# Moving the parameter loads to the sync queue under split semaphores, starting the projection matmuls earlier, and shifting the fast path's evacuation chunks

A Trainium2 kernel in raw Bass, reviewed for correctness before it was run.

## The reference

~~~python
import numpy as np
import jax
import jax.numpy as jnp
def _softmax(x, axis=-1):
    return jax.nn.softmax(x, axis=axis)
def _gelu(x):
    return jax.nn.gelu(x, approximate=True)
def _silu(x):
    return jax.nn.silu(x)
def _sigmoid(x):
    return jax.nn.sigmoid(x)
def _layernorm(x, axis=-1, eps=1e-5):
    m = jnp.mean(x, axis=axis, keepdims=True)
    v = jnp.var(x, axis=axis, keepdims=True)
    return (x - m) / jnp.sqrt(v + eps)
def _scatter_add(tgt, idx, src, axis=0):
    return tgt.at[idx].add(src)
def _segment_sum(src, seg, n):
    return jax.ops.segment_sum(src, seg, n)
kernel_name = 'mk_adj_resnorm_d1_adj_256_132656'
def setup_inputs(seed: int = 0):
    np.random.seed(seed)
    _w = jnp.asarray
    def _rec_inputs():
        import jax
        import jax.numpy as jnp
        _gk = jax.random.key(seed)
        x = -0.0005207 + 1.001 * jax.random.normal(jax.random.fold_in(_gk, 1), (8192, 256), jnp.float32)
        _w = (1.0 + jnp.arange(8192, dtype=jnp.float32)) ** -0.5
        _w = _w / _w.mean()
        _pij = jnp.clip(0.000488281 * _w[:, None] * _w[None, :], 0.0, 1.0)
        _a = jax.random.uniform(jax.random.fold_in(_gk, 2), (8192, 8192)) < _pij
        adj = _a.astype(jnp.int32)
        return x, adj
    x, adj = _rec_inputs()
    def _L0_gnn_setup():
        import jax, jax.numpy as jnp
        import numpy as np
        N, IN_DIM, OUT_DIM = (8192, 256, 256)
        NEG_INF = -1000000000.0
        key = jax.random.key(seed)
        k1, k2, k3, k4 = jax.random.split(key, 4)
        X = jax.random.normal(k1, (N, IN_DIM), dtype=jnp.float32)
        A = jax.random.randint(k2, (N, N), 0, 2).astype(jnp.int32)
        W_fc = jax.random.normal(k3, (IN_DIM, OUT_DIM), dtype=jnp.float32) * (1.0 / np.sqrt(IN_DIM))
        b_fc = jnp.zeros((OUT_DIM,), dtype=jnp.float32)
        w_att = jax.random.normal(k4, (2 * OUT_DIM,), dtype=jnp.float32) * (1.0 / np.sqrt(2 * OUT_DIM))
        b_att = jnp.zeros((), dtype=jnp.float32)
        return {'X': X, 'A': A, 'W_fc': W_fc, 'b_fc': b_fc, 'w_att': w_att, 'b_att': b_att}
    _L0_gnn_all = _L0_gnn_setup()
    _L0_gnn_in = {k: v for k, v in _L0_gnn_all.items() if k in ('W_fc', 'b_fc', 'w_att', 'b_att', )}
    del _L0_gnn_all
    return {
        "x": x,
        "adj": adj,
        "L0_gnn_W_fc": _L0_gnn_in["W_fc"],
        "L0_gnn_b_fc": _L0_gnn_in["b_fc"],
        "L0_gnn_w_att": _L0_gnn_in["w_att"],
        "L0_gnn_b_att": _L0_gnn_in["b_att"],
    }
def reference(x, adj, L0_gnn_W_fc, L0_gnn_b_fc, L0_gnn_w_att, L0_gnn_b_att):
    import jax
    import jax.numpy as jnp
    def _L0_gnn_ref(X, A, W_fc, b_fc, w_att, b_att):
        import jax, jax.numpy as jnp
        import numpy as np
        N, IN_DIM, OUT_DIM = (8192, 256, 256)
        NEG_INF = -1000000000.0
        H = X @ W_fc + b_fc
        d = H.shape[1]
        s_src = H @ w_att[:d]
        s_dst = H @ w_att[d:]
        scores = s_src[:, None] + s_dst[None, :] + b_att
        scores = jnp.where(A > 0, scores, jnp.float32(NEG_INF))
        alpha = jax.nn.softmax(scores, axis=1)
        return alpha @ H
    x = _layernorm(x + _L0_gnn_ref(x, adj, L0_gnn_W_fc, L0_gnn_b_fc, L0_gnn_w_att, L0_gnn_b_att), axis=-1)
    return x
_drawn_inputs = setup_inputs
def setup_inputs(seed=0):
    import zlib
    import numpy as np
    out = dict(_drawn_inputs(seed))
    spreads = {'L0_gnn_b_fc': (0.0, 0.1)}
    factors = {}
    for name, (base, spread) in spreads.items():
        noise = np.random.default_rng([zlib.crc32(name.encode()), seed]).standard_normal(out[name].shape)
        drawn = base * np.exp(spread * noise) if base else spread * noise
        out[name] = jnp.asarray(drawn.astype(out[name].dtype))
    for name, factor in factors.items():
        out[name] = (out[name] * factor).astype(out[name].dtype)
    return out
~~~

## The kernel before

This version passed the check below.

~~~python
from contextlib import ExitStack
import numpy as np
import concourse.bass as bass
from concourse import mybir
F32 = mybir.dt.float32
F16 = mybir.dt.float16
I32 = mybir.dt.int32
ALU = mybir.AluOpType
ACT = mybir.ActivationFunctionType
AX = mybir.AxisListType
P = 128
N = 8192
D = 256
KH = D // P
NT = N // P
JT = 4
IT = 4
GW = IT * P
NG = NT // IT
NC = NT // JT
CW = JT * GW
XB = 8
XT = NT // XB
XW = KH * XT * P
RAW = 4
MSK = 8
XR = 3
HSHIFT = 4
SLOT = 260
C_DST, C_SRC, C_ONE = D, D + 1, D + 2
EPS = 1e-5
NEG_INF = -1.0e9
HI_SCALE = 2.0 ** 9
LO_STEP = 2.0 ** 11
RANGE_MAX = 8.0
NORM2_MAX = 63.0 ** 2
SCORE_MAX = 1.0e6
L_CHUNK, NUM_CHUNK, DEN_CHUNK, B_CHUNK, C_CHUNK = 9, 10, 5, 14, 15
V_PRE = 6
V_SETUP = 1 + IT + 1
V_CHUNK = 1 + JT + 3 + JT
V_END = 1 + IT
V_GROUP = V_SETUP + 2 * NC * V_CHUNK + V_END
def build(nc, x, xT, adjT, W, b_fc, w_att, b_att, out):
    with ExitStack() as ctx:
        def sb(name, shape, dt=F32):
            return ctx.enter_context(nc.sbuf_tensor(name, shape, dt))
        def sem(name):
            return ctx.enter_context(nc.semaphore(name))
        slots = sb("slots", [P, (NT + HSHIFT) * SLOT])
        Hx = slots[:, :].rearrange("p (t c) -> p t c", c=SLOT)
        G = slots[:, :].bitcast(F16).rearrange("p (t c) -> p t c", c=2 * SLOT)
        x_ring = sb("x_ring", [P, XR * XW])
        lo_src = x_ring[:, 0:2 * JT * D].rearrange("p (s t d) -> p s t d", s=2, t=JT)
        rows = x_ring[:, 2 * JT * D:].rearrange("p (b t d) -> p b t d", b=4, t=IT)
        num, xm, xp, y = (rows[:, b, :, :] for b in range(4))
        raw = sb("raw", [P, RAW * CW], I32)
        mask = sb("mask", [P, MSK * CW], F16)
        work = mask[:, :].bitcast(F32).rearrange("p (s w) -> p s w", w=CW)
        Wx = sb("Wx", [P, KH, D + 2])
        bx = sb("bx", [P, D + 2])
        watt = sb("watt", [P, 2 * D])
        batt = sb("batt", [P, 1])
        ones = sb("ones", [P, P])
        ident = sb("ident", [P, P])
        norm2 = sb("norm2", [P, NT])
        Hsum = sb("Hsum", [P, 2, D])
        meanH = sb("meanH", [P, D])
        part = sb("part", [P, 5])
        full = sb("full", [P, 5])
        limit = sb("limit", [P, 5])
        within = sb("within", [P, 5])
        least = sb("least", [P, 1])
        flag = sb("flag", [P, 1], I32)
        shift = sb("shift", [P, 1])
        step_bias = sb("step_bias", [P, 1])
        e = sb("e", [P, NT])
        e_hi = sb("e_hi", [P, NT])
        e_lo = sb("e_lo", [P, NT])
        den_part = sb("den_part", [P, 2, GW])
        den_sum = sb("den_sum", [P, GW])
        lo = sb("lo", [P, IT, D])
        den = sb("den", [P, IT])
        empty = sb("empty", [P, IT])
        rden = sb("rden", [P, IT])
        xg = sb("xg", [P, 2, IT, D])
        stats = sb("stats", [P, IT, 6])
        mv = sb("mv", [P, IT, 2])
        var = sb("var", [P, IT])
        rstd = sb("rstd", [P, IT])
        mhalf = sb("mhalf", [P, IT])
        outg = sb("outg", [P, 2, IT, D])
        junk = outg[:, :, :, :].rearrange("p a t d -> p (a t) d")
        square = junk[:, 6:8, :]
        banks = ctx.enter_context(nc.psum_tensor("banks", [P, 8, 512], F32))
        wx_in = sem("wx_in")
        x_in = [sem(f"x_in{i}") for i in range(XR)]
        raw_in = [sem(f"raw_in{i}") for i in range(RAW)]
        const_set = sem("const_set")
        wx_set = sem("wx_set")
        h_mm = sem("h_mm")
        h_set = sem("h_set")
        sq_set = sem("sq_set")
        hs_set = sem("hs_set")
        mean_mm = sem("mean_mm")
        mean_set = sem("mean_set")
        part_set = sem("part_set")
        full_set = sem("full_set")
        v_pre = sem("v_pre")
        e_set = sem("e_set")
        es_set = sem("es_set")
        seen = sem("seen")
        hi_set = sem("hi_set")
        losrc_set = sem("losrc_set")
        g_set = sem("g_set")
        mask_set = sem("mask_set")
        mm_done = sem("mm_done")
        den_step = sem("den_step")
        dsum_set = sem("dsum_set")
        den_mm = sem("den_mm")
        lo_set = sem("lo_set")
        num_set = sem("num_set")
        small = sem("small")
        x_load = [sem("x_load0"), sem("x_load1")]
        xm_set = sem("xm_set")
        xp_set = sem("xp_set")
        y_set = sem("y_set")
        st_set = sem("st_set")
        mv_set = sem("mv_set")
        var_set = sem("var_set")
        rstd_set = sem("rstd_set")
        out_set = sem("out_set")
        stored = [sem("stored0"), sem("stored1")]
        v_step = sem("v_step")
        src_mm = sem("src_mm")
        max_set = sem("max_set")
        p_set = sem("p_set")
        p_mm = sem("p_mm")
        x_rows = x.rearrange("(g t p) d -> g p t d", t=IT, p=P)
        out_rows = out.rearrange("(g t p) d -> g p t d", t=IT, p=P)
        def load_chunk(sp, n, slot):
            return sp.dma_start(raw[:, slot * CW:(slot + 1) * CW], adjT[n, :, :])
        def raw_slot(c):
            s = c % RAW
            return raw[:, s * CW:(s + 1) * CW]
        def mask_slot(c):
            s = c % MSK
            return mask[:, s * CW:(s + 1) * CW]
        def wait_reg(eng, semaphore, value):
            eng.wait_ge(semaphore, value)
            eng.sem_inc(seen, 1)
        block = ctx.enter_context(nc.Block())
        @block.sync
        def _(sp):
            for i in range(XR):
                sp.dma_start(x_ring[:, i * XW:(i + 1) * XW], xT[i, :, :]).then_inc(x_in[i], 16)
            for i in range(XR, XB):
                sp.wait_ge(h_mm, XT * (i - XR + 1))
                sp.dma_start(x_ring[:, (i % XR) * XW:(i % XR + 1) * XW], xT[i, :, :]).then_inc(x_in[i % XR], 16)
            for c in range(RAW):
                load_chunk(sp, c, c).then_inc(raw_in[c], 16)
            def group(q, par):
                g = 2 * q + par
                first = isinstance(q, int) and q == 0
                for c in range(NC):
                    if not (first and par == 0 and c < RAW):
                        sp.wait_ge(mask_set, NC * g + c - RAW + 1)
                        load_chunk(sp, NC * g + c, c % RAW).then_inc(raw_in[c % RAW], 16)
                    if c == 6 and not first:
                        store(q - 1, par)
                    if c == 8:
                        if not first:
                            sp.wait_ge(xp_set, IT * (g - 1))
                        sp.dma_start(xg[:, par, :, :], x_rows[g, :, :, :]).then_inc(x_load[par], 16)
            def store(q, par):
                sp.wait_ge(out_set, IT * (2 * q + par + 1))
                sp.dma_start(out_rows[2 * q + par, :, :, :], outg[:, par, :, :]).then_inc(stored[par], 16)
            def fast():
                for par in range(2):
                    group(0, par)
                with sp.Fori(1, NG // 2) as q:
                    for par in range(2):
                        group(q, par)
                for par in range(2):
                    store(NG // 2 - 1, par)
                for par in range(2):
                    sp.wait_ge(stored[par], 16 * (NG // 2))
            def general():
                with sp.Fori(0, NG) as g:
                    sp.dma_start(xg[:, 0, :, :], x_rows[g, :, :, :]).then_inc(x_load[0], 16)
                    for s in range(2 * NC):
                        sp.wait_ge(v_step, g * V_GROUP + V_SETUP + s * V_CHUNK + 1)
                        if s < NC - RAW:
                            n = NC * g + s + RAW
                        elif s < 2 * NC - RAW:
                            n = NC * g + (s + RAW - NC)
                        else:
                            n = NC * g + NC + (s + RAW - 2 * NC)
                        load_chunk(sp, n, s % RAW).then_inc(raw_in[s % RAW], 16)
                    sp.wait_ge(v_step, (g + 1) * V_GROUP)
                    sp.dma_start(out_rows[g, :, :, :], outg[:, 0, :, :]).then_inc(stored[0], 16)
                    wait_reg(sp, stored[0], 16 * (g + 1))
                for s in range(RAW):
                    sp.wait_ge(raw_in[s], 16 * (2 * NC // RAW * NG + 1))
            sp.wait_ge(v_pre, V_PRE)
            with sp.If(sp.value_load(flag[0:1, 0:1], min_val=0, max_val=1) != 0):
                fast()
            with sp.Else():
                general()
        @block.gpsimd
        def _(pool):
            nc.gpsimd.memset(ones[:, :], 1.0).then_inc(const_set, 1)
            nc.gpsimd.memset(ident[:, :], 0.0).then_inc(const_set, 1)
            nc.gpsimd.memset(step_bias[:, :], -100.0).then_inc(const_set, 1)
            nc.gpsimd.memset(mhalf[:, :], -0.5).then_inc(const_set, 1)
            nc.gpsimd.memset(Hx[:, :, C_ONE], 1.0).then_inc(const_set, 1)
            nc.gpsimd.memset(limit[:, 0:1], RANGE_MAX).then_inc(const_set, 1)
            nc.gpsimd.memset(limit[:, 2:3], NORM2_MAX).then_inc(const_set, 1)
            nc.gpsimd.memset(limit[:, 1:2], SCORE_MAX).then_inc(const_set, 1)
            nc.gpsimd.memset(limit[:, 3:5], SCORE_MAX).then_inc(const_set, 1)
            pool.wait_ge(const_set, 2)
            nc.gpsimd.affine_select(out=ident[:, :], in_=ident[:, :], compare_op=ALU.not_equal, fill=1.0,
                                    base=0, pattern=[[-1, P]], channel_multiplier=1).then_inc(const_set, 1)
            for t in range(1, NT):
                pool.wait_ge(h_set, t + 1)
                a = Hx[:, HSHIFT, 0:D] if t == 1 else Hsum[:, t % 2, :]
                if t > 1:
                    pool.wait_ge(hs_set, t - 1)
                nc.gpsimd.tensor_tensor(Hsum[:, (t + 1) % 2, :], a, Hx[:, t + HSHIFT, 0:D], ALU.add).then_inc(hs_set, 1)
            pool.wait_ge(part_set, 5)
            nc.gpsimd.partition_all_reduce(full[:, :], part[:, :], P, bass_reduce_max()).then_inc(full_set, 1)
            def rstd_of(mv_count):
                wait_reg(pool, mv_set, IT * mv_count)
                nc.gpsimd.tensor_scalar(var[:, :], mv[:, :, 1], EPS, None, ALU.add).then_inc(var_set, 1)
                pool.wait_ge(var_set, mv_count)
                nc.gpsimd.tensor_tensor(rstd[:, :], var[:, :], mhalf[:, :], ALU.pow).then_inc(rstd_set, 1)
            def finish(q, par):
                h = 2 * q + par
                start = isinstance(q, int) and q == 0 and par == 0
                pool.wait_ge(small, 3 * h + 2)
                pool.wait_ge(x_load[par], 16 * (q + 1))
                for t in range(IT):
                    if not start:
                        wait_reg(pool, xp_set, IT * h)
                    nc.gpsimd.tensor_scalar(xm[:, t, :], meanH[:, :], empty[:, t:t + 1], 1.0, ALU.mult, ALU.mult)\
                      .then_inc(xm_set, 1)
                for t in range(IT):
                    pool.wait_ge(xm_set, IT * h + t + 1)
                    if not start:
                        pool.wait_ge(y_set, IT * h)
                    nc.gpsimd.tensor_tensor(xp[:, t, :], xm[:, t, :], xg[:, par, t, :], ALU.add).then_inc(xp_set, 1)
                rstd_of(h + 1)
            def fast():
                pool.wait_ge(es_set, 1)
                for t in range(NT):
                    b = t // JT
                    if t % JT == 0 and b > 0:
                        pool.wait_ge(losrc_set, JT * b)
                        pool.wait_ge(hi_set, JT * b)
                    nc.gpsimd.tensor_scalar(G[:, t, 0:D], Hx[:, t + HSHIFT, 0:D], e_hi[:, t:t + 1], 1.0,
                                            ALU.mult, ALU.mult).then_inc(hi_set, 1)
                pool.wait_ge(mean_set, 1)
                finish(0, 0)
                with pool.Fori(1, NG // 2) as q:
                    finish(q - 1, 1)
                    finish(q, 0)
                finish(NG // 2 - 1, 1)
            def general():
                with pool.Fori(0, NG) as g:
                    wait_reg(pool, v_step, g * V_GROUP + V_SETUP + NC * V_CHUNK)
                    nc.gpsimd.partition_all_reduce(den_part[:, 1, :], den_part[:, 0, :], P, bass_reduce_max())\
                      .then_inc(max_set, 1)
                    rstd_of(g + 1)
            pool.wait_ge(v_pre, V_PRE)
            with pool.If(pool.value_load(flag[0:1, 0:1], min_val=0, max_val=1) != 0):
                fast()
            with pool.Else():
                general()
        @block.scalar
        def _(act):
            act.dma_start(Wx[:, :, 0:D], W.rearrange("(k p) o -> p k o", p=P)).then_inc(wx_in, 16)
            act.dma_start(watt[:, :], w_att.to_broadcast([P, 2 * D])).then_inc(wx_in, 16)
            act.dma_start(bx[:, 0:D], b_fc.to_broadcast([P, D])).then_inc(wx_in, 16)
            act.dma_start(batt[:, :], b_att.to_broadcast([P, 1])).then_inc(wx_in, 16)
            for t in range(NT):
                act.wait_ge(h_set, t + 1)
                if t >= 2:
                    act.wait_ge(sq_set, t - 1)
                nc.scalar.activation(square[:, t % 2, :], Hx[:, t + HSHIFT, 0:D], ACT.Square,
                                     accum_out=norm2[:, t:t + 1]).then_inc(sq_set, 1)
            act.wait_ge(v_pre, 1)
            nc.scalar.activation(e[:, :], Hx[:, HSHIFT:, C_DST], ACT.Exp, bias=shift[:, 0:1]).then_inc(e_set, 1)
            act.wait_ge(mean_mm, 1)
            nc.scalar.activation(meanH[:, :], banks[:, 4, 0:D], ACT.Copy, scale=1.0 / N).then_inc(mean_set, 1)
            def group(q, par):
                g = 2 * q + par
                zero = isinstance(q, int) and q == 0
                first = zero and par == 0
                for c in range(NC):
                    act.wait_ge(raw_in[c % RAW], 16 * (NC // RAW * g + c // RAW + 1))
                    if not (first and c < MSK):
                        act.wait_ge(mm_done, NC * g + c - MSK + 1)
                        act.wait_ge(den_step, JT * (NC * g + c - MSK + 1))
                    nc.scalar.activation(mask_slot(c), raw_slot(c), ACT.Sigmoid, bias=step_bias[:, 0:1],
                                         scale=200.0).then_inc(mask_set, 1)
                    if first:
                        if c >= 2:
                            act.wait_ge(g_set, c - 1)
                        for t in range(JT * c, JT * (c + 1)):
                            nc.scalar.activation(lo_src[:, c % 2, t % JT, :], Hx[:, t + HSHIFT, 0:D], ACT.Copy,
                                                 scale=e_lo[:, t:t + 1]).then_inc(losrc_set, 1)
                    if c == L_CHUNK and not first:
                        lo_out(q if par else q - 1, 1 - par)
            def lo_out(q, par):
                h = 2 * q + par
                act.wait_ge(mm_done, NC * (h + 1))
                if not (isinstance(q, int) and q == 0 and par == 0):
                    act.wait_ge(num_set, h)
                for t in range(IT):
                    nc.scalar.activation(lo[:, t, :], banks[:, IT * par + t, D:2 * D], ACT.Copy,
                                         scale=1.0 / LO_STEP).then_inc(lo_set, 1)
            def fast():
                act.wait_ge(const_set, 10)
                act.wait_ge(es_set, 2)
                for par in range(2):
                    group(0, par)
                with act.Fori(1, NG // 2) as q:
                    for par in range(2):
                        group(q, par)
                lo_out(NG // 2 - 1, 1)
            def general():
                with act.Fori(0, NG) as g:
                    for c in range(NC):
                        act.wait_ge(v_step, g * V_GROUP + V_SETUP + (NC + c + 1) * V_CHUNK)
                        if c:
                            act.wait_ge(p_mm, NC * g + c)
                        nc.scalar.activation(work[:, 3, :], work[:, 2, :], ACT.Exp).then_inc(p_set, 1)
            act.wait_ge(v_pre, V_PRE)
            with act.If(act.value_load(flag[0:1, 0:1], min_val=0, max_val=1) != 0):
                fast()
            with act.Else():
                general()
        @block.vector
        def _(dve):
            dve.wait_ge(wx_in, 64)
            for k in range(KH):
                for col in range(2):
                    half = watt[:, (1 - col) * D:(2 - col) * D]
                    nc.vector.tensor_tensor_reduce(out=junk[:, 2 * k + col, :], in0=Wx[:, k, 0:D], in1=half, scale=1.0,
                                                   scalar=0.0, op0=ALU.mult, op1=ALU.add,
                                                   accum_out=Wx[:, k, D + col:D + col + 1]).then_inc(wx_set, 1)
            for col in range(2):
                half = watt[:, (1 - col) * D:(2 - col) * D]
                nc.vector.tensor_tensor_reduce(out=junk[:, 4 + col, :], in0=bx[:, 0:D], in1=half, scale=1.0,
                                               scalar=0.0, op0=ALU.mult, op1=ALU.add,
                                               accum_out=bx[:, D + col:D + col + 1]).then_inc(wx_set, 1)
            dve.wait_ge(wx_set, 6)
            for t in range(NT):
                dve.wait_ge(h_mm, t + 1)
                nc.vector.tensor_tensor(Hx[:, t + HSHIFT, 0:D + 2], banks[:, t % 8, 0:D + 2], bx[:, :], ALU.add)\
                  .then_inc(h_set, 1)
            dve.wait_ge(h_set, NT)
            s_dst = Hx[:, HSHIFT:, C_DST]
            nc.vector.tensor_reduce(part[:, 0:1], s_dst, AX.X, ALU.max).then_inc(part_set, 1)
            nc.vector.tensor_reduce(part[:, 1:2], s_dst, AX.X, ALU.min, negate=True).then_inc(part_set, 1)
            nc.vector.tensor_reduce(part[:, 3:4], Hx[:, HSHIFT:, C_SRC], AX.X, ALU.max,
                                    apply_absolute_value=True).then_inc(part_set, 1)
            nc.vector.tensor_reduce(part[:, 4:5], batt[:, :], AX.X, ALU.max,
                                    apply_absolute_value=True).then_inc(part_set, 1)
            dve.wait_ge(sq_set, NT)
            nc.vector.tensor_reduce(part[:, 2:3], norm2[:, :], AX.X, ALU.max).then_inc(part_set, 1)
            dve.wait_ge(full_set, 1)
            nc.vector.tensor_scalar(shift[:, :], full[:, 0:1], -1.0, None, ALU.mult).then_inc(v_pre, 1)
            nc.vector.tensor_tensor(within[:, 0:1], full[:, 0:1], full[:, 1:2], ALU.add).then_inc(v_pre, 1)
            nc.vector.tensor_reduce(within[:, 1:2], full[:, 0:1], AX.X, ALU.max, apply_absolute_value=True).then_inc(v_pre, 1)
            dve.wait_ge(const_set, 10)
            dve.wait_ge(v_pre, 3)
            nc.vector.tensor_tensor(within[:, 2:5], full[:, 2:5], limit[:, 2:5], ALU.is_le).then_inc(v_pre, 1)
            nc.vector.tensor_tensor(within[:, 0:2], within[:, 0:2], limit[:, 0:2], ALU.is_le).then_inc(v_pre, 1)
            dve.wait_ge(v_pre, 5)
            nc.vector.tensor_reduce(flag[:, :], within[:, :], AX.X, ALU.min).then_inc(v_pre, 1)
            dve.wait_ge(e_set, 1)
            nc.vector.tensor_scalar(e_hi[:, :], e[:, :], HI_SCALE, None, ALU.mult).then_inc(es_set, 1)
            nc.vector.tensor_scalar(e_lo[:, :], e[:, :], HI_SCALE * LO_STEP, None, ALU.mult).then_inc(es_set, 1)
            def moments(count):
                for t in range(IT):
                    dve.wait_ge(y_set, count + t + 1)
                    nc.vector.bn_stats(stats[:, t, :], y[:, t, :]).then_inc(st_set, 1)
                for t in range(IT):
                    wait_reg(dve, st_set, count + t + 1)
                    nc.vector.bn_aggr(mv[:, t, :], stats[:, t, :]).then_inc(mv_set, 1)
            def group(q, par):
                g = 2 * q + par
                zero = isinstance(q, int) and q == 0
                first = zero and par == 0
                prev = (q if par else q - 1, 1 - par)
                for c in range(NC):
                    if first:
                        dve.wait_ge(hi_set, JT * (c + 1))
                        dve.wait_ge(losrc_set, JT * (c + 1))
                        tiles = slice(JT * c, JT * (c + 1))
                        nc.vector.scalar_tensor_tensor(out=G[:, tiles, D:2 * D], in0=G[:, tiles, 0:D], scalar=-LO_STEP,
                                                       in1=lo_src[:, c % 2, :, :], op0=ALU.mult, op1=ALU.add)\
                          .then_inc(g_set, 1)
                    dve.wait_ge(mask_set, NC * g + c + 1)
                    for t in range(JT):
                        k = JT * c + t
                        m = mask_slot(c)[:, t * GW:(t + 1) * GW]
                        acc = den_part[:, k % 2, :]
                        if k < 2:
                            if not first:
                                dve.wait_ge(dsum_set, g)
                            nc.vector.tensor_scalar(acc, m, e[:, k:k + 1], None, ALU.mult).then_inc(den_step, 1)
                        else:
                            dve.wait_ge(den_step, NT * g + k - 1)
                            nc.vector.scalar_tensor_tensor(out=acc, in0=m, scalar=e[:, k:k + 1], in1=acc,
                                                           op0=ALU.mult, op1=ALU.add).then_inc(den_step, 1)
                    if not first:
                        if c == NUM_CHUNK:
                            numerators(*prev)
                        if c == B_CHUNK:
                            denominators(*prev)
                            residual(*prev)
                        if c == C_CHUNK:
                            normalise(*prev)
                dve.wait_ge(den_step, NT * (g + 1))
                if not first:
                    dve.wait_ge(den_mm, g)
                nc.vector.tensor_tensor(den_sum[:, :], den_part[:, 0, :], den_part[:, 1, :], ALU.add)\
                  .then_inc(dsum_set, 1)
            def numerators(q, par):
                h = 2 * q + par
                start = isinstance(q, int) and q == 0 and par == 0
                own = banks[:, IT * par:IT * (par + 1), :]
                dve.wait_ge(lo_set, IT * (h + 1))
                if not start:
                    dve.wait_ge(y_set, IT * h)
                nc.vector.tensor_tensor(num[:, :, :], own[:, :, 0:D], lo[:, :, :], ALU.add).then_inc(num_set, 1)
            def denominators(q, par):
                h = 2 * q + par
                start = isinstance(q, int) and q == 0 and par == 0
                own = banks[:, IT * par:IT * (par + 1), :]
                dve.wait_ge(den_mm, h + 1)
                nc.vector.tensor_scalar(den[:, :], own[:, :, D], 1e-30, HI_SCALE, ALU.max, ALU.mult).then_inc(small, 1)
                if not start:
                    dve.wait_ge(xm_set, IT * h)
                nc.vector.tensor_scalar(empty[:, :], own[:, :, D], 0.0, None, ALU.is_equal).then_inc(small, 1)
                dve.wait_ge(small, 3 * h + 1)
                nc.vector.reciprocal(rden[:, :], den[:, :]).then_inc(small, 1)
            def residual(q, par):
                h = 2 * q + par
                start = isinstance(q, int) and q == 0 and par == 0
                dve.wait_ge(num_set, h + 1)
                dve.wait_ge(small, 3 * h + 3)
                if not start:
                    dve.wait_ge(out_set, IT * h)
                    dve.wait_ge(rstd_set, h)
                for t in range(IT):
                    dve.wait_ge(xp_set, IT * h + t + 1)
                    nc.vector.scalar_tensor_tensor(out=y[:, t, :], in0=num[:, t, :], scalar=rden[:, t:t + 1],
                                                   in1=xp[:, t, :], op0=ALU.mult, op1=ALU.add).then_inc(y_set, 1)
                moments(IT * h)
            def normalise(q, par):
                h = 2 * q + par
                dve.wait_ge(rstd_set, h + 1)
                if not (isinstance(q, int) and q == 0):
                    dve.wait_ge(stored[par], 16 * q)
                for t in range(IT):
                    nc.vector.tensor_scalar(outg[:, par, t, :], y[:, t, :], mv[:, t, 0:1], rstd[:, t:t + 1],
                                            ALU.subtract, ALU.mult).then_inc(out_set, 1)
            def fast():
                for par in range(2):
                    group(0, par)
                with dve.Fori(1, NG // 2) as q:
                    for par in range(2):
                        group(q, par)
                last = (NG // 2 - 1, 1)
                numerators(*last)
                denominators(*last)
                residual(*last)
                normalise(*last)
            def general():
                raw_f, score, diff = work[:, 0, :], work[:, 1, :], work[:, 2, :]
                row_max, row_max_all = den_part[:, 0, :], den_part[:, 1, :]
                src_cols = rden
                src_all = xm[:, 0:2, :].rearrange("p t d -> p (t d)")
                diag = lo[:, 0:2, :].rearrange("p t d -> p (t d)")
                def tile(ap, t):
                    return ap[:, t * GW:(t + 1) * GW]
                with dve.Fori(0, NG) as g:
                    done = [0]
                    def step(instruction):
                        done[0] += 1
                        instruction.then_inc(v_step, 1)
                        dve.wait_ge(v_step, g * V_GROUP + done[0])
                    step(nc.vector.tensor_copy(src_cols[:, :], Hx[:, bass.ds(IT * g + HSHIFT, IT), C_SRC]))
                    for t in range(IT):
                        step(nc.vector.tensor_scalar(diag[:, t * P:(t + 1) * P], ident[:, :], src_cols[:, t:t + 1], None,
                                                     ALU.mult))
                    dve.wait_ge(src_mm, g + 1)
                    step(nc.vector.tensor_copy(src_all, banks[:, 4, :]))
                    for s in range(2 * NC):
                        c = s % NC
                        dve.wait_ge(raw_in[s % RAW], 16 * (2 * NC // RAW * g + s // RAW + 1))
                        step(nc.vector.tensor_scalar(raw_f, raw_slot(s), 0.0, None, ALU.is_gt))
                        for t in range(JT):
                            k = JT * c + t
                            step(nc.vector.tensor_scalar(tile(score, t), src_all, Hx[:, k + HSHIFT, C_DST:C_DST + 1],
                                                         batt[:, 0:1], ALU.add, ALU.add))
                        step(nc.vector.tensor_tensor(score, score, raw_f, ALU.mult))
                        step(nc.vector.tensor_scalar(raw_f, raw_f, 1.0, -NEG_INF, ALU.subtract, ALU.mult))
                        if s > NC:
                            dve.wait_ge(p_set, NC * g + s - NC)
                        step(nc.vector.tensor_tensor(diff, score, raw_f, ALU.add))
                        if s == NC:
                            dve.wait_ge(max_set, g + 1)
                        for t in range(JT):
                            if s == 0 and t == 0:
                                step(nc.vector.tensor_copy(row_max, tile(diff, t)))
                            elif s < NC:
                                step(nc.vector.tensor_tensor(row_max, row_max, tile(diff, t), ALU.max))
                            else:
                                step(nc.vector.tensor_tensor(tile(diff, t), tile(diff, t), row_max_all, ALU.subtract))
                    dve.wait_ge(p_mm, NC * (g + 1))
                    dve.wait_ge(x_load[0], 16 * (g + 1))
                    step(nc.vector.reciprocal(rden[:, :], banks[:, 0:IT, C_ONE]))
                    for t in range(IT):
                        nc.vector.scalar_tensor_tensor(out=y[:, t, :], in0=banks[:, t, 0:D], scalar=rden[:, t:t + 1],
                                                       in1=xg[:, 0, t, :], op0=ALU.mult, op1=ALU.add).then_inc(y_set, 1)
                    moments(IT * g)
                    dve.wait_ge(rstd_set, g + 1)
                    for t in range(IT):
                        step(nc.vector.tensor_scalar(outg[:, 0, t, :], y[:, t, :], mv[:, t, 0:1], rstd[:, t:t + 1],
                                                     ALU.subtract, ALU.mult))
                    assert done[0] == V_GROUP
            dve.wait_ge(v_pre, V_PRE)
            with dve.If(dve.value_load(flag[0:1, 0:1], min_val=0, max_val=1) != 0):
                fast()
            with dve.Else():
                general()
        @block.tensor
        def _(pe):
            pe.wait_ge(wx_set, 6)
            for t in range(NT):
                blk, tt = t // XT, t % XT
                if tt == 0:
                    pe.wait_ge(x_in[blk % XR], 16 * (blk // XR + 1))
                if t >= 8:
                    pe.wait_ge(h_set, t - 7)
                xt = x_ring[:, (blk % XR) * XW:(blk % XR + 1) * XW].rearrange("p (k n) -> p k n", k=KH)
                for k in range(KH):
                    last = nc.tensor.matmul(banks[:, t % 8, 0:D + 2], xt[:, k, tt * P:(tt + 1) * P], Wx[:, k, :],
                                            start=(k == 0), stop=(k == KH - 1))
                last.then_inc(h_mm, 1)
            pe.wait_ge(const_set, 10)
            pe.wait_ge(hs_set, NT - 1)
            pe.wait_ge(h_set, NT)
            nc.tensor.matmul(banks[:, 4, 0:D], ones[:, :], Hsum[:, NT % 2, :], start=True, stop=True)\
              .then_inc(mean_mm, 1)
            def group(q, par):
                g = 2 * q + par
                zero = isinstance(q, int) and q == 0
                first = zero and par == 0
                for c in range(NC):
                    pe.wait_ge(mask_set, NC * g + c + 1)
                    if first:
                        pe.wait_ge(g_set, c + 1)
                    if c == 0 and zero and par == 1:
                        pe.wait_ge(mean_set, 1)
                    if c == 0 and not zero:
                        pe.wait_ge(num_set, g - 1)
                        pe.wait_ge(small, 3 * (g - 1))
                    for t in range(JT):
                        for i in range(IT):
                            at = t * GW + i * P
                            last = nc.tensor.matmul(banks[:, IT * par + i, :], mask_slot(c)[:, at:at + P],
                                                    G[:, JT * c + t, 0:2 * D], start=(c == 0 and t == 0),
                                                    stop=(c == NC - 1 and t == JT - 1))
                    last.then_inc(mm_done, 1)
                    if c == DEN_CHUNK and not first:
                        denominators(q if par else q - 1, 1 - par)
            def denominators(q, par):
                h = 2 * q + par
                pe.wait_ge(dsum_set, h + 1)
                pe.wait_ge(num_set, h + 1)
                for i in range(IT):
                    last = nc.tensor.matmul(banks[:, IT * par + i, D:D + 1], den_sum[:, i * P:(i + 1) * P], ones[:, 0:1],
                                            start=True, stop=True)
                last.then_inc(den_mm, 1)
            def fast():
                for par in range(2):
                    group(0, par)
                with pe.Fori(1, NG // 2) as q:
                    for par in range(2):
                        group(q, par)
                denominators(NG // 2 - 1, 1)
            def general():
                pe.wait_ge(mean_set, 1)
                with pe.Fori(0, NG) as g:
                    pe.wait_ge(v_step, g * V_GROUP + 1 + IT)
                    nc.tensor.matmul(banks[:, 4, :], ones[:, :],
                                     lo[:, 0:2, :].rearrange("p t d -> p (t d)"), start=True, stop=True)\
                      .then_inc(src_mm, 1)
                    for c in range(NC):
                        pe.wait_ge(p_set, NC * g + c + 1)
                        for t in range(JT):
                            for i in range(IT):
                                at = t * GW + i * P
                                last = nc.tensor.matmul(banks[:, i, 0:D + 3], work[:, 3, at:at + P],
                                                        Hx[:, JT * c + t + HSHIFT, 0:D + 3],
                                                        start=(c == 0 and t == 0), stop=(c == NC - 1 and t == JT - 1))
                        last.then_inc(p_mm, 1)
            pe.wait_ge(v_pre, V_PRE)
            with pe.If(pe.value_load(flag[0:1, 0:1], min_val=0, max_val=1) != 0):
                fast()
            with pe.Else():
                general()
def bass_reduce_max():
    return bass.bass_isa.ReduceOp.max
def kernel(**inputs):
    import concourse.bacc as bacc
    from concourse.bass_utils import run_bass_kernel_spmd
    x = np.ascontiguousarray(inputs["x"])
    adj = np.asarray(inputs["adj"])
    xT = np.ascontiguousarray(x.reshape(XB, XT * P, KH, P).transpose(0, 3, 2, 1)).reshape(XB, P, XW)
    adjT = np.empty((NG * NC + RAW, P, CW), adj.dtype)
    adjT[:NG * NC] = adj.reshape(NG, GW, NC, JT, P).transpose(0, 2, 4, 3, 1).reshape(NG * NC, P, CW)
    adjT[NG * NC:] = adjT[:RAW]
    arrays = {
        "x": x, "xT": xT, "adjT": adjT,
        "W": np.ascontiguousarray(inputs["L0_gnn_W_fc"]),
        "b_fc": np.asarray(inputs["L0_gnn_b_fc"]).reshape(1, D),
        "w_att": np.asarray(inputs["L0_gnn_w_att"]).reshape(1, 2 * D),
        "b_att": np.asarray(inputs["L0_gnn_b_att"]).reshape(1, 1),
    }
    nc = bacc.Bacc("TRN2", target_bir_lowering=False, num_devices=1)
    args = [nc.dram_tensor(f"in_{k}", a.shape, mybir.dt.from_np(a.dtype), kind="ExternalInput").ap()
            for k, a in arrays.items()]
    out = nc.dram_tensor("out", (N, D), F32, kind="ExternalOutput").ap()
    build(nc, *args, out)
    r = run_bass_kernel_spmd(nc, [{f"in_{k}": a for k, a in arrays.items()}], core_ids=[0])
    return r.results[0]["out"]
~~~

## The change

The revision shortens the prologue. The weight, attention, bias and scalar loads go out first on the sync queue, with one semaphore for `W` and `w_att` and another for the two biases, so the TensorEngine can begin H as soon as the extended weight columns exist. In the fast loop, the low-half copy and the numerator add for the previous row group move two chunks earlier. The store's chunk gets a named constant.

~~~diff
--- before.py
+++ after.py
@@ -34,9 +34,9 @@
 LO_STEP = 2.0 ** 11
 RANGE_MAX = 8.0
 NORM2_MAX = 63.0 ** 2
 SCORE_MAX = 1.0e6
-L_CHUNK, NUM_CHUNK, DEN_CHUNK, B_CHUNK, C_CHUNK = 9, 10, 5, 14, 15
+L_CHUNK, NUM_CHUNK, DEN_CHUNK, B_CHUNK, C_CHUNK, STORE_CHUNK = 7, 8, 5, 14, 15, 6
 V_PRE = 6
 V_SETUP = 1 + IT + 1
 V_CHUNK = 1 + JT + 3 + JT
 V_END = 1 + IT
@@ -93,8 +93,9 @@
         junk = outg[:, :, :, :].rearrange("p a t d -> p (a t) d")
         square = junk[:, 6:8, :]
         banks = ctx.enter_context(nc.psum_tensor("banks", [P, 8, 512], F32))
         wx_in = sem("wx_in")
+        bx_in = sem("bx_in")
         x_in = [sem(f"x_in{i}") for i in range(XR)]
         raw_in = [sem(f"raw_in{i}") for i in range(RAW)]
         const_set = sem("const_set")
         wx_set = sem("wx_set")
@@ -151,8 +152,12 @@
             eng.sem_inc(seen, 1)
         block = ctx.enter_context(nc.Block())
         @block.sync
         def _(sp):
+            sp.dma_start(Wx[:, :, 0:D], W.rearrange("(k p) o -> p k o", p=P)).then_inc(wx_in, 16)
+            sp.dma_start(watt[:, :], w_att.to_broadcast([P, 2 * D])).then_inc(wx_in, 16)
+            sp.dma_start(bx[:, 0:D], b_fc.to_broadcast([P, D])).then_inc(bx_in, 16)
+            sp.dma_start(batt[:, :], b_att.to_broadcast([P, 1])).then_inc(bx_in, 16)
             for i in range(XR):
                 sp.dma_start(x_ring[:, i * XW:(i + 1) * XW], xT[i, :, :]).then_inc(x_in[i], 16)
             for i in range(XR, XB):
                 sp.wait_ge(h_mm, XT * (i - XR + 1))
@@ -165,9 +170,9 @@
                 for c in range(NC):
                     if not (first and par == 0 and c < RAW):
                         sp.wait_ge(mask_set, NC * g + c - RAW + 1)
                         load_chunk(sp, NC * g + c, c % RAW).then_inc(raw_in[c % RAW], 16)
-                    if c == 6 and not first:
+                    if c == STORE_CHUNK and not (isinstance(q, int) and q == 0):
                         store(q - 1, par)
                     if c == 8:
                         if not first:
                             sp.wait_ge(xp_set, IT * (g - 1))
@@ -277,12 +282,8 @@
             with pool.Else():
                 general()
         @block.scalar
         def _(act):
-            act.dma_start(Wx[:, :, 0:D], W.rearrange("(k p) o -> p k o", p=P)).then_inc(wx_in, 16)
-            act.dma_start(watt[:, :], w_att.to_broadcast([P, 2 * D])).then_inc(wx_in, 16)
-            act.dma_start(bx[:, 0:D], b_fc.to_broadcast([P, D])).then_inc(wx_in, 16)
-            act.dma_start(batt[:, :], b_att.to_broadcast([P, 1])).then_inc(wx_in, 16)
             for t in range(NT):
                 act.wait_ge(h_set, t + 1)
                 if t >= 2:
                     act.wait_ge(sq_set, t - 1)
@@ -341,15 +342,16 @@
             with act.Else():
                 general()
         @block.vector
         def _(dve):
-            dve.wait_ge(wx_in, 64)
+            dve.wait_ge(wx_in, 32)
             for k in range(KH):
                 for col in range(2):
                     half = watt[:, (1 - col) * D:(2 - col) * D]
                     nc.vector.tensor_tensor_reduce(out=junk[:, 2 * k + col, :], in0=Wx[:, k, 0:D], in1=half, scale=1.0,
                                                    scalar=0.0, op0=ALU.mult, op1=ALU.add,
                                                    accum_out=Wx[:, k, D + col:D + col + 1]).then_inc(wx_set, 1)
+            dve.wait_ge(bx_in, 32)
             for col in range(2):
                 half = watt[:, (1 - col) * D:(2 - col) * D]
                 nc.vector.tensor_tensor_reduce(out=junk[:, 4 + col, :], in0=bx[:, 0:D], in1=half, scale=1.0,
                                                scalar=0.0, op0=ALU.mult, op1=ALU.add,
@@ -539,9 +541,9 @@
             with dve.Else():
                 general()
         @block.tensor
         def _(pe):
-            pe.wait_ge(wx_set, 6)
+            pe.wait_ge(wx_set, 2 * KH)
             for t in range(NT):
                 blk, tt = t // XT, t % XT
                 if tt == 0:
                     pe.wait_ge(x_in[blk % XR], 16 * (blk // XR + 1))
~~~

## The check

The check is the build for the chip, then a run in the instruction-level simulator with its race detector on. The run must end, and the outputs must be finite and agree with the reference within bounds. The ways it can end:

A. it passes
B. a data race: two accesses to the same memory (SBUF, PSUM or DRAM) that nothing orders, a PSUM bank conflict among them
C. a semaphore race: a wait that different increments can meet, or an increment or clear that is not ordered with a wait and can change what the wait sees
D. deadlock or hang: instructions wait on each other for ever, whether the build finds the cycle, the simulator stops, or the run times out
E. NaN or inf turns up in an output or on the way
F. wrong values: finite, but they differ from the reference by more than the check allows
G. a read of memory that was never written or still holds another tile's data, or an access out of bounds
H. the build refuses the kernel: no space, an operand or instruction that the hardware rules do not allow, or a check of the builder such as low-precision accumulation
I. the chip stops the program with an error

## The review, before the run

**Parameter loads.** `W` and `w_att` each add 16 to `wx_in`, and `dve.wait_ge(wx_in, 32)` is their exact total. `b_fc` and `b_att` each add 16 to `bx_in`, and `dve.wait_ge(bx_in, 32)` is again the full total. Neither wait can pass on a partial mix of completions.
- The first four reductions read only `Wx` and `watt`, both covered by `wx_in`.
- The two bias reductions come after the `bx_in` wait and also read `watt`, which is already covered.
- `batt` is read only on VectorE, in the `part[:, 4:5]` reduction and in `general()`. Both are later in program order than the `bx_in` wait.
- ScalarE reads none of these buffers, so it loses no ordering by no longer issuing the loads.
- Access patterns are unchanged. SP and ACT are both hardware-DGE issuers.

**Earlier PE start.** `pe.wait_ge(wx_set, 2 * KH)` waits for 4. All six increments come from VectorE in order, and the first four write `Wx[:, k, D+col]`. PE therefore sees all of `Wx`, and the DMA of `Wx[:, :, 0:D]` is ordered through VectorE's `wx_in` wait. PE does not read `bx`. The add that reads it still sits behind `dve.wait_ge(wx_set, 6)`. Bank reuse keeps `pe.wait_ge(h_set, t - 7)`, and `x_ring` reuse keeps its `h_mm` wait.

**`L_CHUNK` 9 to 7.** This place deserves the least trust. In group g, before producing mask 7, ScalarE waits `mm_done >= 16g + 7 - 8 + 1 = 16g`. That is exactly what `lo_out` needs for h = g - 1, `NC * (h + 1)`, so no new blocking arises.
- Its other wait, `num_set >= g - 1`, covers the numerators of g - 2, issued in VectorE's group g - 1 at chunk 8. The mask-7 wait `den_step >= 64g` already puts VectorE past that point.
- `lo` is therefore overwritten only after its reader finishes.

**`NUM_CHUNK` 10 to 8.** VectorE reaches numerators after chunk 8, which needs mask 8. ScalarE makes mask 8 after `lo_out`, needing `mm_done >= 16g + 1` and VectorE's chunk 0.
- PE pauses after chunk 5 for `num_set >= g`, with `mm_done` at 16g + 6. That lets ScalarE reach chunk 13 (13 - 7 = 6), well past 8, so there is no cycle.
- `num` reuse waits on `y_set >= IT * h`, produced in the previous group at chunk 14.

**PSUM.** `lo_out` reads the opposite parity's four banks while PE accumulates in its own four.
- VectorE reads the previous banks only after `lo_set >= IT * (h + 1)`.
- PE writes the denominator column only after `num_set >= h + 1`.
- VectorE reads that column after `den_mm`.
- PE reuses the banks after `num_set >= g - 1` and `small >= 3(g - 1)`.

No two engines share a bank unordered. In group (0,1), PE still waits for `mean_set` before touching bank 4.

**Store condition.** In the sync block, `first` already meant a literal `q == 0` for either parity. The new expression is identical, and `STORE_CHUNK` is still 6. `stored` totals are unchanged: 31 stores per parity inside the loop plus one at the end, giving 16 × 32.

**First and last trips.** Group (0,0) skips `lo_out` and numerators. Group (0,1) runs h = 0 without the `num_set` and `y_set` waits, correctly, as nothing precedes it. The tail handles h = 15 exactly as before.

**Other areas.** No buffer is added, only one semaphore. The general branch uses neither moved chunk constant, so the `V_GROUP` counting holds. The arithmetic is unchanged, so the numerics match the version that passed.

Chances: A 94%, B 2%, C 1%, D 1%, E 0.5%, F 0.5%, G 0.5%, H 0.4%, I 0.1%.

Forecast: A.

## The result

The version passed the check.

## Which parts matter

Each of these was run through the same check:

- the change without its part at lines 155 to 169 (from `for i in range(XR):`) of the kernel before: deadlocked ("DeadlockException: Deadlock detected! / simulate(): machine quiescent with 22 timeline(s) still parked — deadlock: /   core 0 I-1254: parked on DeviceAcquire { device: Engine { engine: Activation, component: WAIT_STAGE }, role: OTHER, parts: DeviceParts { mask: 65535, mode: 0 } }")
- the change without its part at lines 281 to 284 (from `act.dma_start(Wx[:, :, 0:D], W.rearrange("(k p) o -> p k o", p=P)).the`) of the kernel before: failed with a data race ("RaceCondition: Single-core race (core 0) / WRITE(Wx) without proper synchronization with prior op WRITE(Wx) that updates wx_in to 16, but this WRITE only waited on wx_in >= 0. Both are SDMA packets (numbered per (queue, engine) ring, over the whole run, in the order their producers registered them): prior is packets on HWDGE queue of SP (qSPDynamicHW) engines 0,1,2,3,4,5,6,7,8,9,10,11,12,13,14,15 (#0 on engine 0); current is packets on HWDGE queue of Activation (qActDynamicHW) engines 0,1,2,3,4,5,6,7,8,9,10,11,12,13,14,15 (#0 on engine 0): different DMA ")
- the change without its part at lines 352 to 543 (from `for col in range(2):`) of the kernel before: failed with a data race ("RaceCondition: Single-core race (core 0) / READ(bx) without proper synchronization with prior op WRITE(bx) that updates bx_in to 16, but this READ only waited on bx_in >= 0. The prior op is SDMA packets on HWDGE queue of SP (qSPDynamicHW) engines 0,1,2,3,4,5,6,7,8,9,10,11,12,13,14,15 (#2 on engine 0). / Prior Instruction I-54 :  SP DMACopy out=[dt.float32@bx_set:[[258, 128], [1, 256]]] in=[dt.float32@in_b_fc_set:[[0, 128], [1, 256]]] queue=qSPDynamicHW mode=Copy oob_is_err=True cce_op=AluOpType.bypass single_packet=False ant_dge_precooked=True  update:S[")

## Why

**Loads and their counts.** The four parameter loads now sit at the head of the sync program. `W` and `w_att` add 16 each to `wx_in`; `b_fc` and `b_att` add 16 each to `bx_in`. VectorE waits for the full 32 on each semaphore, so neither wait can be met by part of a pair. A wait of 16 would not say which load had landed.

Three runs with parts left out pin this down:

- Without the part that adds the loads to the sync program and rewrites the store line, nothing increments `wx_in` or `bx_in`. `dve.wait_ge(wx_in, 32)` is VectorE's first statement, and no issuer precedes it on any engine. PE then waits for `wx_set` and ScalarE for `h_set`, which VectorE would raise later. The run deadlocked. The printed line names one parked ScalarE instruction, so this chain is read from the code.
- With the old ScalarE loads kept as well, both queues write `Wx`. The detector reported a WRITE(Wx) against a prior WRITE(Wx). Addition and deletion had to go together.
- Without the VectorE and PE part that begins at the bias loop, the bias reductions read `bx` after the `wx_in` wait alone. The report says "this READ only waited on bx_in >= 0". So `dve.wait_ge(bx_in, 32)` is what orders that read.

**Earlier PE start.** `pe.wait_ge(wx_set, 2 * KH)` is a wait for 4. VectorE issues the four `Wx` reductions first and the two bias reductions after the `bx_in` wait, so the first four increments belong to the four columns PE reads. The loaded columns are ordered through VectorE's `wx_in` wait. PE never reads `bx`. The add that does still follows `dve.wait_ge(wx_set, 6)`, and bank reuse still has `pe.wait_ge(h_set, t - 7)`. Putting the bias reductions first would let 4 arrive with two columns unwritten (not run).

**Chunk numbers.** At chunk 7 of group g, ScalarE's mask wait is `mm_done >= 16g`, which is also what `lo_out` needs for h = g - 1. VectorE takes the numerators after chunk 8 and waits for `lo_set`. PE takes the denominators after chunk 5 and waits for `num_set`, having brought `mm_done` to 16g + 6. Mask c needs `mm_done` of 16g + c - 7, so ScalarE can run on to mask 13, past mask 8, the last one VectorE needs before the numerators.

With `L_CHUNK` at 14, ScalarE would need 16g + 7 while PE stood after chunk 5 waiting for VectorE, and VectorE for ScalarE: a cycle (not run). Reuse of `lo` is guarded by `num_set >= h`, and reuse of `num` by `y_set >= IT * h`.

**Store condition.** In the sync program `first` is already `isinstance(q, int) and q == 0`, and `STORE_CHUNK` is 6, so the line means what it meant before. Each parity stores seven times in the loop and once after, which meets `16 * (NG // 2)` = 128.

**What is not settled.** No run isolates the chunk numbers, the `wx_set` threshold or the `wx_in` threshold. The pass covers them only together. Nothing shown says which branch of the flag the run took, and the chunk numbers act only in `fast()`.

## On a chip

A pass says nothing of whether the prologue got shorter. The Trainium skill's page "DMA: Bandwidth & Descriptors" states that loads issued from different engines share the same 16 DMA engines, so the move by itself adds no DMA engines: it shifts four issues from ScalarE's sequencer to the sync engine's and puts these loads ahead of the `xT` loads on one queue. Any gain from the earlier matmuls and chunks is not run on a chip.

## The review in hindsight

The deciding steps were the exact totals for `wx_in` and `bx_in`, the order of the six `wx_set` increments, and the 13 - 7 = 6 count showing that PE's pause does not starve ScalarE. The runs with parts left out show that the `bx` read needs its wait on `bx_in`, though they do not test the value 32, and they show that the loads can be neither missing nor issued from both queues.

There is one real flaw. The review says "31 stores per parity inside the loop plus one at the end, giving 16 × 32". `NG` is 16, so `NG // 2` is 8: seven stores in the loop plus one after, and a wait for 128. The same review uses h = 15 for the last group, which contradicts 32 pairs. Its conclusion that the totals are unchanged still holds, because the store condition kept its meaning.

The place it trusted least, `L_CHUNK`, is not tested apart by any run shown.

## What to carry to other kernels

When loads move to another queue, check that each is issued exactly once, and that every reader is ordered, by its own wait or through another engine's, after a value of the semaphore the load now raises that cannot be met before that load has landed (here, the full total). Leaving out one side of such a move gave a deadlock, a write-write race or an unordered read here. When one semaphore is split in two, list the readers of each buffer and find the wait that covers each. When a threshold is lowered to start a consumer early, check that the increments that can meet it are the ones the consumer needs. Here one in-order engine raises them; loads in flight together on one semaphore give no such order.
